# Two layers of cross-attention, routed experts and self-attention

A Trainium2 kernel in raw Bass, and a series of changes to it. Each change is traced through the code, then its result is given.

Each engine runs its own instruction stream inside one block, and every dependency between engines is a hand-placed semaphore count. SP and Pool issue the DMAs. PE works in the PSUM tensors `qm`, `ts` and `wk`, and the two banks of `wk` are handed out by the `JOBS` list, with `job_mm` counting results made and `job_act` and `job_dve` counting results taken. Pool builds the constants and raises `const` once per step, so that names such as `C_VST` stand for positions in that sequence. In the setup of layer 0, PE puts key and value products into banks of `ts` and counts them with `kv_mm`; VectorE's `take_k(0)` and `take_v(0)` evacuate them, and PE waits for `vst_ready` and `kparts_ready` before `cross_attention("A")`.

## The inputs

The reference program's inputs, by name, type and shape:

~~~text
x: float32 [2, 512, 128]
ctx_1024: float32 [2, 77, 128]
mask_Bx1xSxS2_ik1: int32 [2, 1, 512, 77]
g_xattn: float32 [2]
g_ffn: float32 [2]
L0_xattn_Wq: float32 [128, 128]
L0_xattn_bq: float32 [128]
L0_xattn_Wk: float32 [128, 128]
L0_xattn_bk: float32 [128]
L0_xattn_Wv: float32 [128, 128]
L0_xattn_bv: float32 [128]
L0_xattn_Wo: float32 [128, 128]
L0_xattn_bo: float32 [128]
L0_ffn_router_w: float32 [128, 8]
L0_ffn_w1: float32 [8, 128, 512]
L0_ffn_b1: float32 [8, 512]
L0_ffn_w2: float32 [8, 512, 128]
L0_ffn_b2: float32 [8, 128]
L0_ffn_sw1: float32 [128, 512]
L0_ffn_sb1: float32 [512]
L0_ffn_sw2: float32 [512, 128]
L0_ffn_sb2: float32 [128]
L1_xattn_Wv: float32 [128, 128]
L1_xattn_Wk: float32 [128, 128]
L1_xattn_Wq: float32 [128, 128]
L1_xattn_Wo: float32 [128, 128]
L1_xattn_bo: float32 [128]
L1_ffn_router_prob: float32 [4, 256, 4]
L1_ffn_norm_w: float32 [128]
L1_ffn_norm_b: float32 [128]
L1_ffn_q_w: float32 [128, 128]
L1_ffn_q_b: float32 [128]
L1_ffn_k_w: float32 [128, 128]
L1_ffn_k_b: float32 [128]
L1_ffn_v_w: float32 [128, 128]
L1_ffn_v_b: float32 [128]
L1_ffn_o_w: float32 [128, 128]
L1_ffn_o_b: float32 [128]
~~~

## The kernel

This version passes the check below. Parts that the changes do not touch are left out, as marked.

~~~python
from contextlib import ExitStack
import numpy as np
import concourse.bass as bass
from concourse import mybir
F32 = mybir.dt.float32
BF16 = mybir.dt.bfloat16
I32 = mybir.dt.int32
U32 = mybir.dt.uint32
ALU = mybir.AluOpType
ACT = mybir.ActivationFunctionType
AX = mybir.AxisListType
P = 128
B = 2
S = 512
D = 128
NT = B * S // P
TB = S // P
H = 16
DH = D // H
NK = 77
E = 8
F = 512
FC = F // P
CAP = 320
SLOTS = E * CAP
ST = SLOTS // P
NTOK = B * S
ROW = D + 1
H2 = 8
DH2 = D // H2
EPS = 1e-5
SHARED_SCALE = 0.1
BIG = float(2.0 ** 100)
NONE = 4096.0
FEPS = float(np.finfo(np.float32).eps)
QROW = NK
MROW = QROW + 6 * DH
MROW2 = 6 * DH2
QPART = (0, 0, 0, 1, 1, 2)
KPART = (0, 1, 2, 0, 1, 0)
HEADS_OF_WEIGHT = {"L0_xattn_Wq": H, "L0_xattn_Wk": H, "L1_xattn_Wq": H, "L1_xattn_Wk": H, "L1_ffn_q_w": 8, "L1_ffn_k_w": 8}
HEADS_OF = [H2 >> e for e in range(TB)]
NQ = [P * sum(h < n for n in HEADS_OF) for h in range(H2)]
PACKS = [[(0, 0), (1, 512), (4, 896)], [(2, 0), (3, 256), (5, 512), (6, 640), (7, 768)]]
PACK_W = [1024, 896]
PACK_AT = [0, 1024]
# ... lines 47 to 49 left out
O_AT = [[(0, 0)], [(1, 0), (4, 3 * P)], [(2, 0), (5, 2 * P), (6, 3 * P)], [(3, 0), (7, 2 * P)]]
WEIGHTS = ["L0_xattn_Wq", "L0_xattn_Wk", "L0_xattn_Wv", "L0_xattn_Wo",
           "L1_xattn_Wq", "L1_xattn_Wk", "L1_xattn_Wv", "L1_xattn_Wo",
           "L1_ffn_q_w", "L1_ffn_k_w", "L1_ffn_v_w", "L1_ffn_o_w"]
QK_ROWS = [("L0_xattn_bq", "L0_xattn_bk"), ("L1_ffn_q_b", "L1_ffn_k_b")]
ROWS = [("L0_ffn_b1", E * FC), ("L0_ffn_sb1", FC), ("L1_ffn_norm_w", 1), ("L1_ffn_norm_b", 1)]
ROW_AT = {"L0_xattn_bq": 0, "L0_xattn_bk": 1}
# ... lines 57 to 60 left out
NROWS = _n - 2
ROW_AT["L1_ffn_q_b"], ROW_AT["L1_ffn_k_b"] = _n, _n + 1
NCOLS = _n + 2
BC = ["L0_xattn_bv", "L0_xattn_bo", "L0_ffn_sb2", "L1_xattn_bo", "L1_ffn_v_b", "L1_ffn_o_b"]
BC_AT = {name: i for i, name in enumerate(BC)}
def work_jobs():
    jobs = []
    def add(who, *names):
        jobs.extend((name, who) for name in names)
# ... lines 70 to 99 left out
JOBS = work_jobs()
JOB = {name: n for n, (name, _) in enumerate(JOBS)}
def taken(n):
    who = JOBS[n][1]
    return who, sum(1 for _, w in JOBS[:n + 1] if w == who)
LN = {(L, b): 2 * i + b for i, L in enumerate("ABCD") for b in range(B)}
XI = {("A", 0): 0, ("A", 1): 1, ("C", 0): 2, ("C", 1): 3, ("D", 0): 4, ("D", 1): 5}
O_N = {(L, b, k): 4 * i + 2 * b + k + 1 for i, L in enumerate("AC") for b in range(B) for k in range(2)}
QM_UNITS = {"A": 16, "C": 16, "D": len(QM2)}
T_UNITS = 8
LEAD = 4
T_AFTER = {"A": (9, 11, 13, 15), "C": (9, 11, 13, 15), "D": (8, 10, 12, 14)}
def qm_index(L, b, u):
    before = {"A": 0, "C": 32, "D": 64}[L]
    return before + b * QM_UNITS[L] + u
def t_index(L, b, u):
    return ({"A": 0, "C": 2, "D": 4}[L] + b) * T_UNITS + u
def build(nc, a, out):
    with ExitStack() as ctx:
        def sb(name, shape, dt=F32):
            return ctx.enter_context(nc.sbuf_tensor(name, shape, dt))
        def sem(name):
            return ctx.enter_context(nc.semaphore(name))
        def dram(name, shape, dt):
            return nc.dram_tensor(name, shape, dt, kind="Internal").ap()
        qm = ctx.enter_context(nc.psum_tensor("qm", [P, 2, 512], F32))
        ts = ctx.enter_context(nc.psum_tensor("ts", [P, 4, 512], F32))
        wk = ctx.enter_context(nc.psum_tensor("wk", [P, 2, 512], F32))
# ... lines 128 to 244 left out
        qparts_ready, k2parts_ready, kpad = sem("qparts_ready"), sem("k2parts_ready"), sem("kpad")
        qst_in = [sem(f"qst_in{i}") for i in range(6)]
        k2st_in = [sem(f"k2st_in{i}") for i in range(2)]
        nst_in = [sem(f"nst_in{i}") for i in range(6)]
# ... lines 249 to 262 left out
        out_sem = sem("out_sem")
        def done(*name):
            who, value = taken(JOB[name])
            return (job_dve if who == "dve" else job_act), value
        norm_w, norm_b = (col[:, ROW_AT[n]:ROW_AT[n] + 1] for n in ("L1_ffn_norm_w", "L1_ffn_norm_b"))
        EV_WEIGHTS, EV_SOME0, EV_CONTEXT, EV_MASK, EV_SOME1 = range(1, 6)
        def q_bank(L, b, u):
            n = qm_index(L, b, u)
            if b == 1 and u > T_AFTER[L][0] - 2:
                return qm[:, n % 2, :], 2
            return (qm if n % 4 < 2 else ts)[:, n % 4, :], 4
        def o_banks(b, k):
            return ts[:, 0:2, :] if b == 1 and k == 1 else qm[:, 0:2, :]
        def q_parts(L, b):
            return parts[1 if L != "D" and b == 1 else 0]
        C_IDENT, C_HALF, C_IDENTB, C_ONES, C_KST, C_KID, C_VST, C_KST1, C_TRI, C_IOTA, C_SIDX, C_KST2 = range(2, 14)
        x_dram = a["x"].rearrange("b (t p) d -> p b t d", p=P)
        out_dram = out.rearrange("b (t p) d -> p b t d", p=P)
        block = ctx.enter_context(nc.Block())
        @block.sync
        def _(sp):
            def bcast(name):
                return a[name].partition_broadcast(P)
            def row(name):
                src = a[name]
                src = src.rearrange("e (c p) -> (e c) p", p=D) if len(src.shape) == 2 else src.rearrange("(c p) -> c p", p=D)
                at = ROW_AT[name] - 2
                return rows[at:at + dict(ROWS)[name], :], src
            def weights(g):
                for i in range(4 * g, 4 * g + 4):
                    sp.dma_start(wn[:, i, :], a[WEIGHTS[i]]).then_inc(w_in[g], 16)
            def k_ones(L):
                for b in range(B):
                    sp.dma_start(kst[MROW:MROW + 3, L, :, b, 0:NK], onesb[0:3, 0:NK].unsqueeze(1).broadcast_to([3, H, NK])).then_inc(kst_in[L], 16)
            def k_stack(L):
                sp.wait_ge(kparts_ready, L + 1)
                for j, part in enumerate(KPART):
                    sp.dma_start(kst[QROW + DH * j:QROW + DH * j + DH, L, :, :, :].rearrange("p h b k -> p h (b k)"),
                                 kparts[L][:, part, :, :].rearrange("p b k -> p (b k)")).then_inc(kst_in[L], 16)
            def q_stack(L, b):
                i = XI[L, b]
                dh, nh, row0 = (DH2, H2, 0) if L == "D" else (DH, H, QROW)
                for part in range(3):
                    sp.wait_ge(qparts_ready, 3 * i + part + 1)
                    for j in (j for j in range(6) if QPART[j] == part):
                        sp.dma_start(qst[row0 + dh * j:row0 + dh * j + dh, b, 0:nh, :], q_parts(L, b)[:, part, :]).then_inc(qst_in[i], 16)
            def k2_stack(b):
                for part in range(3):
                    sp.wait_ge(k2parts_ready, 3 * b + part + 1)
                    for j in (j for j in range(6) if KPART[j] == part):
                        sp.dma_start(kst2[DH2 * j:DH2 * j + DH2, b, :, :], parts[1][:, part, :]).then_inc(k2st_in[b], 16)
            def max_rows(L, b):
                i = XI[L, b]
                nh = H2 if L == "D" else H
                row = MROW2 if L == "D" else MROW
                sp.wait_ge(*done("nT", L, b))
                sp.dma_start(qst[row:row + 3, b, 0:nh, :], nsT[0:3 * nh, :]).then_inc(nst_in[i], 16)
            sp.dma_start(x[:, 0:TB, :], x_dram[:, 0]).then_inc(x_in[0], 16)
            sp.dma_start(mask_i[:, :, :], a["mask_Bx1xSxS2_ik1"].rearrange("b o (t p) k -> p (b o t) k", p=P)).then_inc(mask_in, 16)
            weights(0)
            sp.dma_start(ctx_sb[:, :, :], a["ctx_1024"].rearrange("b k d -> k b d")).then_inc(ctx_in, 16)
            for j, name in enumerate(QK_ROWS[0]):
                sp.dma_start(qk_rows[j:j + 1, 0, :], a[name].rearrange("(c p) -> c p", p=D)).then_inc(rows_in, 16)
            sp.dma_start(x[:, TB:NT, :], x_dram[:, 1]).then_inc(x_in[1], 16)
            for i, name in enumerate(BC[:2]):
                sp.dma_start(bc[:, BC_AT[name], :], bcast(name)).then_inc(bc_in, 16)
            weights(1)
            sp.wait_ge(const, C_KST)
            k_ones(0)
            for j, name in enumerate(QK_ROWS[1]):
                sp.dma_start(qk_rows[j:j + 1, 1, :], a[name].rearrange("(c p) -> c p", p=D)).then_inc(rows3_in, 16)
            k_stack(0)
            q_stack("A", 0)
            q_stack("A", 1)
            sp.dma_start(gates_in[:, 0:2], bcast("g_xattn")).then_inc(gate_in, 16)
            sp.dma_start(gates_in[:, 2:4], bcast("g_ffn")).then_inc(gate_in, 16)
            weights(2)
            for name, _ in ROWS:
                sp.dma_start(*row(name)).then_inc(rows2_in, 16)
            max_rows("A", 0)
            for name in BC[2:]:
                sp.dma_start(bc[:, BC_AT[name], :], bcast(name)).then_inc(bc2_in, 16)
            sp.wait_ge(const, C_KST1)
            k_ones(1)
            sp.dma_start(rw[:, :], a["L0_ffn_router_w"]).then_inc(moe_in[0], 16)
            sp.dma_start(sw1[:, :], a["L0_ffn_sw1"]).then_inc(moe_in[0], 16)
            sp.dma_start(sw2[:, :, :], a["L0_ffn_sw2"].rearrange("(c p) h -> p c h", p=P)).then_inc(moe_in[0], 16)
            max_rows("A", 1)
            k_stack(1)
            for e in range(E):
                sp.dma_start(w1[:, e, :], a["L0_ffn_w1"][e]).then_inc(moe_in[1], 16)
                sp.dma_start(w2[:, e, :, :], a["L0_ffn_w2"][e].rearrange("(c p) h -> p c h", p=P)).then_inc(moe_in[2], 16)
            sp.dma_start(b2[:, :, :], bcast("L0_ffn_b2")).then_inc(moe_in[2], 16)
            sp.wait_ge(fill_src, 1)
            sp.dma_start(xs_d.rearrange("(i p) r -> p i r", p=P), fill[:, :].unsqueeze(1).broadcast_to([P, ST, ROW])).then_inc(fill_xs, 16)
            sp.dma_start(y_d.rearrange("(c t p) d -> p (c t) d", p=P, t=NT), fill[:, 0:D].unsqueeze(1).broadcast_to([P, 2 * NT, D])).then_inc(fill_y, 16)
            sp.wait_ge(scat, 16 * 2 * NT)
            xs_v = xs_d.rearrange("(i p) r -> p i r", p=P)
# ... lines 361 to 365 left out
            for b in range(B):
                for c in range(2):
                    t = slice(TB * b, TB * b + TB)
                    sp.dma_start(y12[:, c, t, :], y_v[:, c, t, :]).then_inc(y_in[b], 16)
            for b in range(B):
# ... lines 371 to 383 left out
        def _(pool):
            n_own = [0]
            def own(ins):
                n_own[0] += 1
                ins.then_inc(pol, 1)
                pool.wait_ge(pol, n_own[0])
            pool.memset(ident[:, :], 0.0).then_inc(const, 1)
            pool.wait_ge(const, 1)
            pool.affine_select(out=ident[:, :], in_=ident[:, :], compare_op=ALU.not_equal, fill=1.0, base=0,
                               pattern=[[-1, P]], channel_multiplier=1).then_inc(const, 1)
            pool.memset(half[:, :], -0.5).then_inc(const, 1)
            pool.wait_ge(const, C_IDENT)
            pool.tensor_copy(identb[:, :], ident[:, :]).then_inc(const, 1)
            pool.memset(onesb[:, :], 1.0).then_inc(const, 1)
            def pow_rstd(L, b):
                n = 2 if L == "D" else 1
                pool.wait_ge(var_ready, LN[L, b] + 1)
                pool.tensor_tensor(rstd[:, b, 0:n, :], ve[:, b, 0:n, :],
                                   half[:, 0:n * TB].rearrange("p (n t) -> p n t", n=n), ALU.pow).then_inc(rstd_ready, 1)
            pool.wait_ge(const, C_HALF)
            pow_rstd("A", 0)
            pool.memset(kst[:, 0, :, :, :].rearrange("p h b k -> p (h b k)").bitcast(U32), 0).then_inc(const, 1)
            pow_rstd("A", 1)
            def mask_rows(b):
                c = slice(S * b, S * b + S)
                pool.dma_start(qst[0:NK, b, :, :], mnegT[:, c].unsqueeze(1).broadcast_to([NK, H, S])).then_inc(mask_rows_in[b], 16)
            pool.wait_ge(setup_ev, EV_MASK)
            mask_rows(0)
            pool.wait_ge(const, C_KST)
            kid = kst[0:NK, 0, :, :, 0:NK].rearrange("p h b k -> p (h b) k")
            pool.affine_select(out=kid, in_=kid, compare_op=ALU.not_equal, fill=BIG, base=0,
                               pattern=[[0, H * B], [-1, NK]], channel_multiplier=1).then_inc(const, 1)
            for L in range(2):
                own(pool.memset(vst[L][:, :, :, :], 0.0))
            for L in range(2):
                m = pool.memset(vst[L][0:NK, :, :, DH:DH + 1], 1.0)
                if L == 0:
                    own(m)
            m.then_inc(const, 1)
            pool.memset(kst[:, 1, :, :, :].rearrange("p h b k -> p (h b k)").bitcast(U32), 0).then_inc(const, 1)
            pool.affine_select(out=trib[:, :], in_=onesb[:, :], compare_op=ALU.is_gt, fill=0.0, base=0,
                               pattern=[[1, P]], channel_multiplier=-1).then_inc(const, 1)
            pool.wait_ge(qst_in[XI["A", 0]], 96)
            mask_rows(1)
            pool.memset(fill[:, 0:D], 0.0)
            pool.memset(fill[:, D:ROW], NONE).then_inc(fill_src, 1)
            own(pool.iota(iota8i[:, :, :], pattern=[[0, NT], [1, E]], base=-E, channel_multiplier=0))
            own(pool.tensor_copy(iota8[:, :, :], iota8i[:, :, :]))
            own(pool.iota(toki[:, :], pattern=[[P, NT]], base=0, channel_multiplier=1))
            pool.tensor_copy(xn[:, :, D], toki[:, :]).then_inc(const, 1)
            own(pool.iota(sidx_i[:, :], pattern=[[0, ST // 5], [P, 5]], base=0, channel_multiplier=1))
            own(pool.tensor_copy(sidx[:, :], sidx_i[:, :]))
            own(pool.tensor_scalar(sidx_t[:, :], sidx[:, :], float(CAP), float(-CAP), ALU.is_ge, ALU.mult))
            pool.tensor_tensor(sidx[:, :], sidx[:, :], sidx_t[:, :], ALU.add).then_inc(const, 1)
            def x_bias(L, b, row, x_ready, value):
                pool.wait_ge(x_ready, value)
                t = slice(TB * b, TB * b + TB)
                pool.tensor_tensor(xb[:, t, :], x[:, t, :], bc[:, row, :].unsqueeze(1).broadcast_to([P, TB, D]),
                                   ALU.add).then_inc(xb_ready, 1)
            pool.wait_ge(rows3_in, 32)
            pool.tensor_copy(qk_perm[:, 1, :].rearrange("c (d h) -> c h d", h=H2),
                             qk_rows[:, 1, :].rearrange("c (h d) -> c h d", h=H2)).then_inc(perm_ready[1], 1)
            pool.wait_ge(bc_in, 32)
            pool.wait_ge(bc2_in, 16 * (len(BC) - 2))
# ... lines 448 to 478 left out
            own(pool.memset(vst2[:, :, :, :, DH2:DH2 + 1], 1.0))
            pool.memset(kst2[MROW2:MROW2 + 3, :, :, :], 1.0).then_inc(const, 1)
            pool.wait_ge(const, C_KST2)
            for b in range(B):
                pool.wait_ge(*done("q", "C", b))
# ... lines 484 to 499 left out
        def _(pe):
            def wait_bank(n):
                if n >= 2:
                    who, value = taken(n - 2)
                    pe.wait_ge(job_dve if who == "dve" else job_act, value)
                return wk[:, n % 2, :]
            def transposes_x(L, b):
                w = wait_bank(JOB["xT", L, b])
                for t in range(TB):
                    pe.wait_ge(xn_ready, TB * LN[L, b] + t + 1)
                    m = pe.transpose(w[:, P * t:P * t + P], xn[:, TB * b + t, 0:D], ident[:, :])
                m.then_inc(job_mm, 1)
            def x_cols(b, t=None):
                return xT[:, S * b:S * b + S] if t is None else xT[:, S * b + P * t:S * b + P * t + P]
            def wait_taken(name):
                pe.wait_ge(*done(*name))
            def project_q(L, b):
                w = wait_bank(JOB["q", L, b])
                wait_taken(("xT", L, b))
                pe.matmul(w, wT[:, 0 if L == "A" else 4, :], x_cols(b), start=True, stop=True).then_inc(job_mm, 1)
            def project_d(b, name):
                w = wait_bank(JOB[name, "D", b])
                wait_taken(("xT", "D", b))
                if name == "v":
                    for t in range(TB):
                        m = pe.matmul(w[:, P * t:P * t + P], x_cols(b, t), wT[:, 10, :], start=True, stop=True)
                else:
                    m = pe.matmul(w, wT[:, 8 if name == "q" else 9, :], x_cols(b), start=True, stop=True)
                m.then_inc(job_mm, 1)
            def scores_q(L, b, u):
# ... lines 530 to 533 left out
                if u == 0:
                    pe.wait_ge(qst_in[XI[L, b]], 96)
                    if L == "A":
                        pe.wait_ge(mask_rows_in[b], 16)
                        pe.wait_ge(kst_in[0], 16 * 8)
                        pe.wait_ge(const, C_KID)
                    if L == "C":
                        pe.wait_ge(kst_in[1], 16 * 8)
                    if L == "D":
                        pe.wait_ge(k2st_in[b], 96)
                        pe.wait_ge(const, C_KST2)
                if L == "D":
                    e, h = QM2[u]
# ... lines 547 to 555 left out
            def transposes_max(L, b):
                nh = 3 * (H2 if L == "D" else H)
                w = wait_bank(JOB["nT", L, b])
                pe.wait_ge(nsp_ready, XI[L, b] + 1)
                wb = w.bitcast(BF16)
                src = nsp[:, :, :, :].rearrange("p t s h -> p (t s h)")
                for t in range(TB):
                    m = pe.transpose(wb[0:nh, P * t:P * t + P], src[:, nh * t:nh * t + nh], identb[:, :])
                m.then_inc(job_mm, 1)
            def scores_t(L, b, u):
                n = t_index(L, b, u)
                if u == 0:
                    pe.wait_ge(nst_in[XI[L, b]], 16)
                if b == 0 and u < 2:
                    pe.wait_ge(qm_max, qm_index(L, 1, T_AFTER[L][0] - 2) + 1)
# ... lines 571 to 584 left out
            def values(L, b, g):
                w = wait_bank(JOB["pv", L, b, g])
                if b == 0 and g == 0:
                    pe.wait_ge(vst_ready, 2)
                pe.wait_ge(t_exp, t_index(L, b, 2 * g + 1) + 1)
                for j in range(4):
                    h = 4 * g + j
                    m = pe.matmul(w[32 * j:32 * j + 32, :], vst[0 if L == "A" else 1][:, b, h, :], pr[:, h, :],
                                  start=True, stop=True)
                m.then_inc(job_mm, 1)
            def values_d(b, kt):
                bank = wk[:, JOB["pv", "D", 0] % 2, :] if b == 0 else qm[:, 0, :]
                if kt == 0:
                    if b == 0:
                        wait_bank(JOB["pv", "D", 0])
                    wait_taken(("v", "D", b))
                pe.wait_ge(t_exp, t_index("D", b, 2 * kt + 1) + 1)
# ... lines 602 to 612 left out
            def token_major(L, b, k):
                wait_taken(("pv", L, b, 2 * k + 1))
                if (b, k) in ((0, 1), (1, 0)):
                    pe.wait_ge(o_taken, O_N[L, b, k] - 1)
                for i in range(2):
                    for t in range(TB):
                        m = pe.transpose(o_banks(b, k)[:, i, P * t:P * t + P], oT[:, 2 * k + i, P * t:P * t + P], ident[:, :])
                m.then_inc(o_mm, 1)
            def channel_major(L, b):
                w = wait_bank(JOB["onT", L, b])
                pe.wait_ge(o_taken, O_N[L, b, 1])
                for t in range(TB):
                    m = pe.transpose(w[:, P * t:P * t + P], on[:, t, :], ident[:, :])
                m.then_inc(job_mm, 1)
            def project_out(L, b):
                w = wait_bank(JOB["y", L, b])
                wait_taken(("onT", L, b))
                for t in range(TB):
                    m = pe.matmul(w[:, P * t:P * t + P], onT[:, P * t:P * t + P], wT[:, 3 if L == "A" else 7, :],
                                  start=True, stop=True)
                m.then_inc(job_mm, 1)
            def token_major_d(b):
                w = wait_bank(JOB["oT", "D", b, 0])
                if b == 0:
                    wait_taken(("pv", "D", 0))
# ... lines 638 to 643 left out
            def channel_major_d(b):
                w = wait_bank(JOB["onT", "D", b])
                wait_taken(("oT", "D", b, 0))
                for e in range(TB):
                    n = D >> e
                    m = pe.transpose(w[0:n, P * e:P * e + P], on[:, e, 0:n], ident[:, :])
                m.then_inc(job_mm, 1)
            def project_out_d(b):
                w = wait_bank(JOB["y", "D", b])
                wait_taken(("onT", "D", b))
                for e in range(TB):
                    n = D >> e
                    m = pe.matmul(w[:, P * e:P * e + n], onT[0:n, P * e:P * e + P], wT[0:n, 11, 0:n], start=True, stop=True)
                m.then_inc(job_mm, 1)
            def later_weights():
                for g in (1, 2):
                    w = wait_bank(JOB["weights", g])
                    pe.wait_ge(w_in[g], 64)
                    for i in range(4):
                        m = pe.transpose(w[:, P * i:P * i + P], wn[:, 4 * g + i, :], ident[:, :])
                    m.then_inc(job_mm, 1)
                w = wait_bank(JOB["columns",])
                pe.wait_ge(rows2_in, 16 * len(ROWS))
                pe.wait_ge(perm_ready[1], 1)
                pe.transpose(w[:, 2:2 + NROWS], rows[:, :], ident[0:NROWS, 0:NROWS])
                pe.transpose(w[:, 2 + NROWS:NCOLS], qk_perm[:, 1, :], ident[0:2, 0:2]).then_inc(job_mm, 1)
            def logits(b):
                w = wait_bank(JOB["logits", b])
                wait_taken(("xT", "B", b))
                if b == 0:
                    pe.wait_ge(moe_in[0], 48)
                for t in range(TB):
                    m = pe.matmul(w[:, E * t:E * t + E], x_cols(b, t), rw[:, :], start=True, stop=True)
                m.then_inc(job_mm, 1)
            def positions(c):
                w = wait_bank(JOB["pos", c])
                pe.wait_ge(hot_ready, c + 1)
                chosen = hotb[:, c, :, :].rearrange("p t e -> p (t e)")
# ... lines 682 to 689 left out
            def key_product(k_out, layer):
                return pe.matmul(k_out, wT[:, 4 * layer + 1, :], ctxT[:, :], start=True, stop=True)
            def value_products(v_out, layer):
                for b in range(B):
                    m = pe.matmul(v_out[:, P * b:P * b + P], ctxT[:, NK * b:NK * b + NK], wT[:, 4 * layer + 2, :],
                                  start=True, stop=True)
                return m
            def some_rows(b, bank):
                pe.wait_ge(some_ready, 1)
                for t in range(TB):
                    tt = TB * b + t
                    m = pe.matmul(bank[:, P * t:P * t + P], some_b[:, tt:tt + 1].broadcast_to([P, P]), identb[:, :], start=True, stop=True)
                m.then_inc(setup_mm, 1)
            def keys_and_values_c():
                w = wait_bank(JOB["kv", "C"])
                wait_taken(("weights", 1))
                key_product(w[:, 0:B * NK], 1)
                value_products(w[0:NK, 2 * P:4 * P], 1).then_inc(job_mm, 1)
            def scores_and_maxima(L):
                for u in range(QM_UNITS[L]):
# ... lines 710 to 723 left out
            def cross_attention(L):
# ... lines 725 to 749 left out
                channel_major(L, 1)
            pe.wait_ge(const, C_IDENT)
            pe.wait_ge(w_in[0], 64)
            for i in range(4):
                m = pe.transpose(ts[:, 0, P * i:P * i + P], wn[:, i, :], ident[:, :])
            m.then_inc(setup_mm, 1)
            pe.wait_ge(const, C_IDENTB)
            some_rows(0, qm[:, 1, :])
            pe.wait_ge(perm_ready[0], 1)
            pe.wait_ge(ctx_in, 16)
            pe.transpose(ts[:, 1, 0:2], qk_perm[:, 0, :], ident[0:2, 0:2])
            for b in range(B):
                m = pe.transpose(ts[:, 1, P + NK * b:P + NK * b + NK], ctx_sb[:, b, :], ident[0:NK, 0:NK])
            m.then_inc(setup_mm, 1)
            transposes_x("A", 0)
            pe.wait_ge(setup_ev, EV_CONTEXT)
            key_product(ts[:, 2, 0:B * NK], 0).then_inc(kv_mm, 1)
            project_q("A", 0)
            pe.wait_ge(mneg_ready, 1)
            for t in range(NT):
                m = pe.transpose(qm[:, 0, :].bitcast(BF16)[0:NK, P * t:P * t + P], mneg[:, t, :], identb[:, :])
            m.then_inc(setup_mm, 1)
            value_products(ts[0:NK, 1, 2 * P:4 * P], 0).then_inc(kv_mm, 1)
            transposes_x("A", 1)
            some_rows(1, ts[:, 3, :])
            project_q("A", 1)
            pe.wait_ge(setup_ev, EV_SOME1)
            pe.wait_ge(vst_ready, 2)
            pe.wait_ge(kparts_ready, 1)
            cross_attention("A")
            project_out("A", 1)
            logits(0)
            transposes_x("B", 1)
            logits(1)
            def hidden(n, lhs, rhs, width):
                if n >= 4:
                    pe.wait_ge(hid_act, n - 3)
                elif n == 0:
                    pe.wait_ge(t_exp, t_index("A", 1, T_UNITS - 1) + 1)
                pe.matmul(ts[:, n % 4, 0:width], lhs, rhs, start=True, stop=True).then_inc(hid_mm, 1)
            for c in range(FC):
                for b in range(B):
# ... lines 792 to 803 left out
            for n in range(ST // 4):
                w = wait_bank(JOB["xg", n])
                pe.wait_ge(xg_in[n], 16)
                for j in range(4):
                    m = pe.transpose(w[:, P * j:P * j + P], xg[:, 4 * n + j, 0:D], ident[:, :])
                m.then_inc(job_mm, 1)
            def expert_hidden(e):
                if e == 0:
                    pe.wait_ge(moe_in[1], 16 * E)
                who, value = taken(JOB["xg", (CAP * (e + 1) - 1) // 512])
                pe.wait_ge(job_act, value)
                for c in range(FC):
                    hidden(2 * FC + FC * e + c, w1[:, e, P * c:P * c + P], xgT[:, CAP * e:CAP * e + CAP], CAP)
# ... lines 817 to 875 left out
        def _(act):
            def job(name):
                n = JOB[name]
                act.wait_ge(job_mm, n + 1)
                return wk[:, n % 2, :]
            def take_weights(g, w):
                nh = HEADS_OF_WEIGHT[WEIGHTS[4 * g]]
                act.activation(wT[:, 4 * g:4 * g + 2, :].rearrange("p i (d h) -> p i h d", h=nh),
                               w[:, 0:2 * P].rearrange("p (i h d) -> p i h d", i=2, h=nh), ACT.Copy)
                return act.activation(wT[:, 4 * g + 2:4 * g + 4, :].rearrange("p i d -> p (i d)"), w[:, 2 * P:4 * P], ACT.Copy)
# ... lines 886 to 897 left out
            def take_onT(L, b):
                act.activation(onT[:, :], job(("onT", L, b)), ACT.Copy).then_inc(job_act, 1)
            def take_qk(L, b, name):
                w = job((name, L, b))
                if name == "q":
# ... lines 903 to 907 left out
                    else:
                        act.wait_ge(qst_in[XI[{("C", 0): ("A", 0), ("D", 0): ("C", 0), ("D", 1): ("D", 0)}[L, b]]], 96)
                else:
                    dst, high, ready, before = kf2, parts[1][:, 0, :], k2parts_ready, 3 * b
                    scale, bias = float(D) ** -0.5, bk2[:, 0:1]
                    if b == 0:
                        act.wait_ge(bk2_ready, 1)
                    act.wait_ge(qst_in[XI["C", 1]] if b == 0 else k2st_in[0], 96)
                if before > 0:
                    act.wait_ge(ready, before)
# ... lines 918 to 923 left out
            def exps(L, b, u):
# ... lines 925 to 927 left out
                if L == "D":
                    kt, k = u // 2, u % 2
                    if b == 1 and u % 2 == 0:
                        if kt < TB - 1:
                            act.wait_ge(pr_used, kt + 1)
                        else:
                            act.wait_ge(job_mm, JOB["pv", L, 0] + 1)
                    act.activation(pr2[:, kt, PACK_AT[k]:PACK_AT[k] + PACK_W[k]], src[:, 0:PACK_W[k]], ACT.Exp).then_inc(t_exp, 1)
                else:
                    if b == 1 and u % 2 == 0:
                        act.wait_ge(job_mm, JOB["pv", L, 0, u // 2] + 1)
                    act.activation(pr[:, 2 * u:2 * u + 2, :].rearrange("p h n -> p (h n)"), src, ACT.Exp).then_inc(t_exp, 1)
            act.wait_ge(setup_mm, 1)
            take_weights(0, ts[:, 0, :]).then_inc(setup_ev, 1)
            act.wait_ge(setup_mm, 2)
            act.activation(someB[:, 0:S], qm[:, 1, :], ACT.Copy).then_inc(setup_ev, 1)
            act.wait_ge(setup_mm, 3)
            act.activation(ctxT[:, :], ts[:, 1, P:P + B * NK], ACT.Copy)
            act.activation(col[:, 0:2], ts[:, 1, 0:2], ACT.Copy).then_inc(setup_ev, 1)
            take_xT("A", 0)
            act.wait_ge(setup_mm, 4)
            act.activation(mnegT[:, :], qm[:, 0, :].bitcast(BF16)[0:NK, :], ACT.Copy).then_inc(setup_ev, 1)
            take_xT("A", 1)
            act.wait_ge(setup_mm, 5)
            act.activation(someB[:, S:2 * S], ts[:, 3, :], ACT.Copy).then_inc(setup_ev, 1)
            act.wait_ge(gate_in, 32)
            act.activation(tg[:, :], gates_in[:, :], ACT.Tanh).then_inc(tg_ready, 1)
            for g in (1, 2):
                take_weights(g, job(("weights", g))).then_inc(job_act, 1)
            act.activation(col[:, 2:NCOLS], job(("columns",))[:, 2:NCOLS], ACT.Copy).then_inc(job_act, 1)
            def attention(L):
                for b in range(B):
                    for u in range(T_UNITS):
                        exps(L, b, u)
# ... lines 962 to 967 left out
            for n in range(2 * FC):
                c, b = n // 2, n % 2
                act.wait_ge(hid_mm, n + 1)
                k = ROW_AT["L0_ffn_sb1"] + c
                act.activation(hs[:, c, S * b:S * b + S], ts[:, n % 4, :], ACT.Silu, bias=col[:, k:k + 1]).then_inc(hid_act, 1)
            for n in range(ST // 4):
                w = job(("xg", n))
                act.activation(xgT[:, 512 * n:512 * n + 512], w, ACT.Copy).then_inc(job_act, 1)
            for e in range(E):
# ... lines 977 to 979 left out
                for c in range(FC):
                    n = 2 * FC + FC * e + c
                    act.wait_ge(hid_mm, n + 1)
                    k = ROW_AT["L0_ffn_b1"] + FC * e + c
                    act.activation(he[:, e % 3, c, :], ts[:, n % 4, 0:CAP], ACT.Silu, bias=col[:, k:k + 1]).then_inc(hid_act, 1)
            for b in range(B):
                take_xT("C", b)
# ... lines 987 to 997 left out
        def _(v):
            n_own = [0]
            def own(ins):
                n_own[0] += 1
                ins.then_inc(dve, 1)
                v.wait_ge(dve, n_own[0])
            def job(name):
                n = JOB[name]
                v.wait_ge(job_mm, n + 1)
                return wk[:, n % 2, :]
# ... lines 1008 to 1017 left out
            def norm(L, b):
                v.wait_ge(rstd_ready, LN[L, b] + 1)
                for t in range(TB):
                    v.tensor_scalar(xn[:, TB * b + t, 0:D], x[:, TB * b + t, :], mv[:, b, t, 0:1],
                                    rstd[:, b, 1 if L == "D" else 0, t:t + 1], ALU.subtract, ALU.mult).then_inc(xn_ready, 1)
            def split3(src, rest, dst, ready, before=None):
                def part(ins, s):
                    if before is None:
                        own(ins)
                    else:
                        ins.then_inc(ready, 1)
                        v.wait_ge(ready, before + s + 1)
                part(v.tensor_copy(dst[0], src), 0)
                own(v.tensor_tensor(rest, src, dst[0], ALU.subtract))
                part(v.tensor_copy(dst[1], rest), 1)
                v.tensor_tensor(dst[2], rest, dst[1], ALU.subtract).then_inc(ready, 1)
            def take_q(L, b):
                i = XI[L, b]
                w = job(("q", L, b))
                v.wait_ge(setup_ev, EV_CONTEXT if b == 0 else EV_SOME1)
                k = ROW_AT["L0_xattn_bq"]
                v.scalar_tensor_tensor(qf[:, :], w, col[:, k:k + 1], someB[:, S * b:S * b + S], ALU.add, ALU.mult).then_inc(job_dve, 1)
                v.wait_ge(*done("q", L, b))
                split3(qf[:, :], qr[:, :], [q_parts(L, b)[:, s, :] for s in range(3)], qparts_ready, 3 * i)
            def split_rest(L, b, name):
                src, dst, ready, before = ((qf[:, :], q_parts(L, b), qparts_ready, 3 * XI[L, b]) if name == "q" else
                                           (kf2, parts[1], k2parts_ready, 3 * b))
                v.wait_ge(ready, before + 1)
                own(v.tensor_tensor(qr[:, :], src, dst[:, 0, :], ALU.subtract))
                v.tensor_copy(dst[:, 1, :], qr[:, :]).then_inc(ready, 1)
                v.wait_ge(ready, before + 2)
                v.tensor_tensor(dst[:, 2, :], qr[:, :], dst[:, 1, :], ALU.subtract).then_inc(ready, 1)
                v.wait_ge(ready, before + 3)
            def take_v2(b):
                w = job(("v", "D", b))
                v.tensor_tensor(vst2[:, b, :, :, 0:DH2], w.rearrange("p (t h d) -> p t h d", t=TB, d=DH2),
                                bc[:, BC_AT["L1_ffn_v_b"], :].rearrange("p (h d) -> p h d", d=DH2).unsqueeze(1).broadcast_to([P, TB, H2, DH2]),
                                ALU.add).then_inc(job_dve, 1)
# ... lines 1056 to 1077 left out
            def take_nT(L, b):
                i = XI[L, b]
                nh = H2 if L == "D" else H
                if i >= 1:
                    v.wait_ge(nst_in[i - 1], 16)
                w = job(("nT", L, b))
                v.tensor_copy(nsT[0:3 * nh, :], w.bitcast(BF16)[0:3 * nh, 0:S]).then_inc(job_dve, 1)
# ... lines 1085 to 1096 left out
            def take_onT(L, b):
                w = job(("onT", L, b))
                if L == "D":
                    for e in range(TB):
                        n = D >> e
                        m = v.tensor_copy(onT[0:n, P * e:P * e + P], w[0:n, P * e:P * e + P])
                    m.then_inc(job_dve, 1)
                else:
                    v.tensor_copy(onT[:, :], w).then_inc(job_dve, 1)
# ... lines 1106 to 1118 left out
            def divide_d(b):
# ... lines 1120 to 1123 left out
                for n0, k, dst in ((0, 8, on[:, 0:2, 0:64].rearrange("p t (j d) -> p t j d", d=DH2)),
# ... lines 1125 to 1131 left out
                    else:
                        by = by.unsqueeze(2)
                    m = v.tensor_tensor(dst, src, by.broadcast_to([P] + ([2, 4] if k == 8 else [k]) + [DH2]), ALU.mult)
                m.then_inc(job_dve, 1)
            def residual(L, b):
# ... lines 1137 to 1143 left out
                else:
                    g = 0 if L == "A" else 1
                    t = slice(TB * b, TB * b + TB)
                    m = v.scalar_tensor_tensor(x[:, t, :].rearrange("p t d -> p (t d)"), w, tg[:, g:g + 1],
                                               xb[:, t, :].rearrange("p t d -> p (t d)"), ALU.mult, ALU.add)
                m.then_inc(job_dve, 1)
                v.wait_ge(*done("y", L, b))
            def take_k(L):
                k_in = (ts[:, 2, :] if L == 0 else wk[:, JOB["kv", "C"] % 2, :])[:, 0:B * NK]
                k = ROW_AT["L0_xattn_bk"]
                if L == 1:
                    v.wait_ge(qst_in[XI["A", 1]], 96)
                    v.memset(kparts[1][:, :, :, NK:P], 0.0).then_inc(kpad, 1)
                v.wait_ge(kpad, L + 1)
                if L == 0:
                    v.wait_ge(kv_mm, 1)
                    own(v.tensor_scalar(kf[:, :], k_in, col[:, k:k + 1], float(DH) ** -0.5, ALU.add, ALU.mult))
                else:
                    v.wait_ge(job_mm, JOB["kv", "C"] + 1)
                    own(v.tensor_scalar(kf[:, :], k_in, float(DH) ** -0.5, None, ALU.mult))
                split3(kf[:, :].rearrange("p (b k) -> p b k", b=B), kr[:, :].rearrange("p (b k) -> p b k", b=B),
                       [kparts[L][:, s, :, 0:NK] for s in range(3)], kparts_ready)
            def take_v(L):
                v_in = (ts[0:NK, 1, :] if L == 0 else wk[0:NK, JOB["kv", "C"] % 2, :])[:, 2 * P:4 * P]
                v.wait_ge(const, C_VST)
                if L == 0:
                    v.wait_ge(kv_mm, 2)
                    v.wait_ge(bc_in, 32)
                for b in range(B):
                    src = v_in[:, P * b:P * b + P].rearrange("p (h d) -> p h d", d=DH)
                    dst = vst[L][0:NK, b, :, 0:DH]
                    if L == 0:
                        bv = bc[0:NK, BC_AT["L0_xattn_bv"], :].rearrange("p (h d) -> p h d", d=DH)
                        m = v.tensor_tensor(dst, src, bv, ALU.add)
                        m.then_inc(vst_ready, 1)
                    elif b == 0:
                        v.tensor_copy(dst, src)
                    else:
                        v.tensor_copy(dst, src).then_inc(job_dve, 1)
# ... lines 1183 to 1203 left out
            def take_logits(b):
                w = job(("logits", b))
                lv = w[:, 0:TB * E].rearrange("p (t e) -> p t e", e=E)
                t = slice(TB * b, TB * b + TB)
                own(v.tensor_reduce(best[:, t], lv, AX.X, ALU.max))
                v.tensor_tensor(lg[:, t, :], lv, best[:, t].unsqueeze(2).broadcast_to([P, TB, E]), ALU.subtract).then_inc(job_dve, 1)
            def cross_attention(L, following):
                maxima(L)
# ... lines 1212 to 1235 left out
            v.tensor_copy(qk_perm[:, 0, :].rearrange("c (d h) -> c h d", h=H),
                          qk_rows[:, 0, :].rearrange("c (h d) -> c h d", h=H)).then_inc(perm_ready[0], 1)
            norm("A", 0)
            own(v.tensor_scalar(none[:, :], some[:, :], -1.0, 1.0, ALU.mult, ALU.add))
# ... lines 1240 to 1253 left out
            wide = lambda t: t.unsqueeze(2).broadcast_to([P, NT, E])
            v.wait_ge(const, C_SIDX)
            take_logits(1)
            v.wait_ge(ex_ready, 1)
# ... lines 1258 to 1260 left out
            def choose(src, c):
                own(v.tensor_reduce(g12[:, c, :], src, AX.X, ALU.max))
                own(v.tensor_tensor(cand[:, :, :], src, wide(g12[:, c, :]), ALU.is_equal))
                own(v.tensor_tensor(cand[:, :, :], cand[:, :, :], iota8[:, :, :], ALU.mult))
                own(v.tensor_reduce(first[:, :], cand[:, :, :], AX.X, ALU.min))
                v.tensor_tensor(hotb[:, c, :, :], iota8[:, :, :], wide(first[:, :]), ALU.is_equal).then_inc(hot_ready, 1)
                v.tensor_tensor(hot[:, c, :, :], iota8[:, :, :], wide(first[:, :]), ALU.is_equal)
                own(v.tensor_scalar(s12[:, c, :], first[:, :], float(CAP), float(CAP * E), ALU.mult, ALU.add))
            def slots(c):
# ... lines 1270 to 1276 left out
                else:
                    v.tensor_tensor(rt[:, c, :, :], wv, n1[:, :].unsqueeze(1).broadcast_to([P, NT, E]), ALU.add).then_inc(job_dve, 1)
                    v.wait_ge(*done("pos", 1))
                    own(v.tensor_tensor(rt[:, c, :, :], rt[:, c, :, :], hot[:, c, :, :], ALU.mult))
# ... lines 1281 to 1361 left out
INS = ["x", "ctx_1024", "mask_Bx1xSxS2_ik1", "g_xattn", "g_ffn", "L0_xattn_Wq", "L0_xattn_bq", "L0_xattn_Wk",
# ... lines 1363 to 1366 left out
def kernel(**inputs):
# ... lines 1368 to 1371 left out
    for name in INS:
        arr = np.ascontiguousarray(inputs[name])
        arrays[f"in_{name}"] = arr
        args[name] = nc.dram_tensor(f"in_{name}", arr.shape, mybir.dt.from_np(arr.dtype), kind="ExternalInput").ap()
    out = nc.dram_tensor("out_x", (B, S, D), F32, kind="ExternalOutput").ap()
# ... lines 1377 to 1380 left out
~~~

## The check

Each version is built for the chip and then run in the instruction-level simulator with its race detector on. The run must end, and the outputs must be finite and agree with the reference within bounds. A version can fail by a data race (a PSUM bank conflict among them), a semaphore race, a deadlock, NaN or inf, wrong values, a read of memory that it has not written, or a refusal by the build. The simulator fills memory that was never written with NaN and refuses most reads of bytes that still belong to an earlier tile.

## Change 1, to the kernel above

~~~diff
--- before.py
+++ after.py
@@ -773,6 +773,7 @@
             transposes_x("A", 1)
             some_rows(1, ts[:, 3, :])
             project_q("A", 1)
+            value_products(ts[0:NK, 2, 2 * P:4 * P], 0).then_inc(kv_mm, 1)
             pe.wait_ge(setup_ev, EV_SOME1)
             pe.wait_ge(vst_ready, 2)
             pe.wait_ge(kparts_ready, 1)
@@ -1164,7 +1165,7 @@
                 split3(kf[:, :].rearrange("p (b k) -> p b k", b=B), kr[:, :].rearrange("p (b k) -> p b k", b=B),
                        [kparts[L][:, s, :, 0:NK] for s in range(3)], kparts_ready)
             def take_v(L):
-                v_in = (ts[0:NK, 1, :] if L == 0 else wk[0:NK, JOB["kv", "C"] % 2, :])[:, 2 * P:4 * P]
+                v_in = (ts[0:NK, 2, :] if L == 0 else wk[0:NK, JOB["kv", "C"] % 2, :])[:, 2 * P:4 * P]
                 v.wait_ge(const, C_VST)
                 if L == 0:
                     v.wait_ge(kv_mm, 2)
~~~

The change adds a second layer-0 `value_products` call, into `ts[0:NK, 2, 2 * P:4 * P]` after `project_q("A", 1)`, and makes `take_v(0)` read that bank. Two things are to be checked: whether the PE's write into bank 2 of `ts` is ordered against `take_k(0)` reading the keys there, and whether `kv_mm` reaching 2 implies that the values `take_v(0)` reads have been written.

`key_product(ts[:, 2, 0:B * NK], 0)` raises `kv_mm` to 1 and fills columns 0 to 153 of bank 2; `take_k(0)` reads them after `v.wait_ge(kv_mm, 1)`. The PE wait that names its result, `pe.wait_ge(kparts_ready, 1)`, stands below the added call. This place need not be settled, because the second one fails whatever order holds here.

The call into `ts[0:NK, 1, 2 * P:4 * P]` is still there and raises `kv_mm` from 1 to 2. The added call follows `transposes_x("A", 1)`, `some_rows(1, ts[:, 3, :])` and `project_q("A", 1)`, nine PE instructions and their waits later, and raises it to 3. `take_v(0)` still has `v.wait_ge(kv_mm, 2)`.

So the bank 1 products release VectorE, which now reads columns 256 to 511 of bank 2. Ahead of the added call the only write to that bank is the key product, which ends at column 153. The other waits in `take_v(0)`, on `const` and `bc_in`, concern Pool and SP. Nothing holds the read back until the added call has written, and a read that comes first meets PSUM columns that nothing has written.

Verdict: it reads memory that it has not written, or goes out of bounds.

Result: the version read memory that it had not written, or went out of bounds.

~~~text
RuntimeError: Attempt to read data for psum tensor ts (id: 2) accessed memory that's uninitialized
~~~

## Change 2, to the kernel above

This one passes the check and is taken as given; a later change starts from it.

~~~diff
--- before.py
+++ after.py
@@ -275,7 +275,7 @@
             return ts[:, 0:2, :] if b == 1 and k == 1 else qm[:, 0:2, :]
         def q_parts(L, b):
             return parts[1 if L != "D" and b == 1 else 0]
-        C_IDENT, C_HALF, C_IDENTB, C_ONES, C_KST, C_KID, C_VST, C_KST1, C_TRI, C_IOTA, C_SIDX, C_KST2 = range(2, 14)
+        C_IDENT, C_HALF, C_IDENTB, C_ONES, C_KST, C_KID, C_KST1, C_TRI, C_VST, C_IOTA, C_SIDX, C_KST2 = range(2, 14)
         x_dram = a["x"].rearrange("b (t p) d -> p b t d", p=P)
         out_dram = out.rearrange("b (t p) d -> p b t d", p=P)
         block = ctx.enter_context(nc.Block())
@@ -294,6 +294,9 @@
             def k_ones(L):
                 for b in range(B):
                     sp.dma_start(kst[MROW:MROW + 3, L, :, b, 0:NK], onesb[0:3, 0:NK].unsqueeze(1).broadcast_to([3, H, NK])).then_inc(kst_in[L], 16)
+            def mask_rows(b):
+                c = slice(S * b, S * b + S)
+                sp.dma_start(qst[0:NK, b, :, :], mnegT[:, c].unsqueeze(1).broadcast_to([NK, H, S])).then_inc(mask_rows_in[b], 16)
             def k_stack(L):
                 sp.wait_ge(kparts_ready, L + 1)
                 for j, part in enumerate(KPART):
@@ -326,17 +329,20 @@
             sp.dma_start(x[:, TB:NT, :], x_dram[:, 1]).then_inc(x_in[1], 16)
             for i, name in enumerate(BC[:2]):
                 sp.dma_start(bc[:, BC_AT[name], :], bcast(name)).then_inc(bc_in, 16)
-            weights(1)
             sp.wait_ge(const, C_KST)
             k_ones(0)
-            for j, name in enumerate(QK_ROWS[1]):
-                sp.dma_start(qk_rows[j:j + 1, 1, :], a[name].rearrange("(c p) -> c p", p=D)).then_inc(rows3_in, 16)
             k_stack(0)
+            sp.wait_ge(setup_ev, EV_MASK)
+            mask_rows(0)
             q_stack("A", 0)
+            mask_rows(1)
             q_stack("A", 1)
             sp.dma_start(gates_in[:, 0:2], bcast("g_xattn")).then_inc(gate_in, 16)
             sp.dma_start(gates_in[:, 2:4], bcast("g_ffn")).then_inc(gate_in, 16)
+            weights(1)
             weights(2)
+            for j, name in enumerate(QK_ROWS[1]):
+                sp.dma_start(qk_rows[j:j + 1, 1, :], a[name].rearrange("(c p) -> c p", p=D)).then_inc(rows3_in, 16)
             for name, _ in ROWS:
                 sp.dma_start(*row(name)).then_inc(rows2_in, 16)
             max_rows("A", 0)
@@ -404,15 +410,13 @@
             pow_rstd("A", 0)
             pool.memset(kst[:, 0, :, :, :].rearrange("p h b k -> p (h b k)").bitcast(U32), 0).then_inc(const, 1)
             pow_rstd("A", 1)
-            def mask_rows(b):
-                c = slice(S * b, S * b + S)
-                pool.dma_start(qst[0:NK, b, :, :], mnegT[:, c].unsqueeze(1).broadcast_to([NK, H, S])).then_inc(mask_rows_in[b], 16)
-            pool.wait_ge(setup_ev, EV_MASK)
-            mask_rows(0)
             pool.wait_ge(const, C_KST)
             kid = kst[0:NK, 0, :, :, 0:NK].rearrange("p h b k -> p (h b) k")
             pool.affine_select(out=kid, in_=kid, compare_op=ALU.not_equal, fill=BIG, base=0,
                                pattern=[[0, H * B], [-1, NK]], channel_multiplier=1).then_inc(const, 1)
+            pool.memset(kst[:, 1, :, :, :].rearrange("p h b k -> p (h b k)").bitcast(U32), 0).then_inc(const, 1)
+            pool.affine_select(out=trib[:, :], in_=onesb[:, :], compare_op=ALU.is_gt, fill=0.0, base=0,
+                               pattern=[[1, P]], channel_multiplier=-1).then_inc(const, 1)
             for L in range(2):
                 own(pool.memset(vst[L][:, :, :, :], 0.0))
             for L in range(2):
@@ -420,11 +424,6 @@
                 if L == 0:
                     own(m)
             m.then_inc(const, 1)
-            pool.memset(kst[:, 1, :, :, :].rearrange("p h b k -> p (h b k)").bitcast(U32), 0).then_inc(const, 1)
-            pool.affine_select(out=trib[:, :], in_=onesb[:, :], compare_op=ALU.is_gt, fill=0.0, base=0,
-                               pattern=[[1, P]], channel_multiplier=-1).then_inc(const, 1)
-            pool.wait_ge(qst_in[XI["A", 0]], 96)
-            mask_rows(1)
             pool.memset(fill[:, 0:D], 0.0)
             pool.memset(fill[:, D:ROW], NONE).then_inc(fill_src, 1)
             own(pool.iota(iota8i[:, :, :], pattern=[[0, NT], [1, E]], base=-E, channel_multiplier=0))
@@ -769,10 +768,10 @@
             for t in range(NT):
                 m = pe.transpose(qm[:, 0, :].bitcast(BF16)[0:NK, P * t:P * t + P], mneg[:, t, :], identb[:, :])
             m.then_inc(setup_mm, 1)
-            value_products(ts[0:NK, 1, 2 * P:4 * P], 0).then_inc(kv_mm, 1)
             transposes_x("A", 1)
             some_rows(1, ts[:, 3, :])
             project_q("A", 1)
+            value_products(ts[0:NK, 2, 2 * P:4 * P], 0).then_inc(kv_mm, 1)
             pe.wait_ge(setup_ev, EV_SOME1)
             pe.wait_ge(vst_ready, 2)
             pe.wait_ge(kparts_ready, 1)
@@ -1164,7 +1163,7 @@
                 split3(kf[:, :].rearrange("p (b k) -> p b k", b=B), kr[:, :].rearrange("p (b k) -> p b k", b=B),
                        [kparts[L][:, s, :, 0:NK] for s in range(3)], kparts_ready)
             def take_v(L):
-                v_in = (ts[0:NK, 1, :] if L == 0 else wk[0:NK, JOB["kv", "C"] % 2, :])[:, 2 * P:4 * P]
+                v_in = (ts[0:NK, 2, :] if L == 0 else wk[0:NK, JOB["kv", "C"] % 2, :])[:, 2 * P:4 * P]
                 v.wait_ge(const, C_VST)
                 if L == 0:
                     v.wait_ge(kv_mm, 2)
~~~

## Change 3, on top of change 2

~~~diff
--- before.py
+++ after.py
@@ -768,6 +768,7 @@
             for t in range(NT):
                 m = pe.transpose(qm[:, 0, :].bitcast(BF16)[0:NK, P * t:P * t + P], mneg[:, t, :], identb[:, :])
             m.then_inc(setup_mm, 1)
+            value_products(ts[0:NK, 1, 2 * P:4 * P], 0).then_inc(kv_mm, 1)
             transposes_x("A", 1)
             some_rows(1, ts[:, 3, :])
             project_q("A", 1)
~~~

The change adds a layer-0 `value_products` call into `ts[0:NK, 1, 2 * P:4 * P]`, incrementing `kv_mm`, before `transposes_x("A", 1)`, and keeps the later call into bank 2. Two things are to be checked: whether `kv_mm` reaching 2 implies that the bank `take_v(0)` reads has been written, and whether the write into bank 1 follows ScalarE's reads of `ts[:, 1, :]`.

In the version it starts from, `kv_mm` has two increments: the key product into bank 2, then the values into `ts[0:NK, 2, 2 * P:4 * P]` after `project_q("A", 1)`. The added call stands between them, so it takes the count from 1 to 2 and the bank 2 values take it to 3. `take_v(0)` reads `ts[0:NK, 2, :]` after `v.wait_ge(kv_mm, 2)`, which the bank 1 products now satisfy. Its waits on `const` and `bc_in` say nothing of PE, and `pe.wait_ge(vst_ready, 2)` follows the bank 2 write.

Bank 1 itself is safe. ScalarE's copies out of `ts[:, 1, :]` raise `setup_ev` to `EV_CONTEXT`, and PE waits for that before `key_product`, ahead of the added call.

What remains is PE writing and VectorE reading bank 2 of `ts` on partitions 0 to 76 with no order between them. The Trainium skill's page "PSUM — Partial Sum Buffer" states that two engines on one bank and quadrant are not arbitrated. This is a data race.

Verdict: it fails with a data race.

Result: the version failed with a data race.

~~~text
PsumBankConflict: PSUM bank conflict (core 0): DVE READ(ts) and the earlier PE WRITE(ts) both use PSUM bank 4, partitions 0-31, and nothing orders them: the earlier instruction is PE instruction #38 and engine DVE is only synchronized with PE instructions through #27. Two engines may not access one 2048-byte PSUM bank within the same 32-partition quadrant at the same time, reads included and whether or not their bytes overlap (here partitions 0-76 on PE and 0-76 on DVE): the bank is one single-ported RAM per partition and the hardware does not arbitrate. On trn2 the NEFF runs to completion and NRT reports TRAINIUM_NC_ERROR_TYPE_PSUM_COLLISION (NRT_EXEC_COMPLETED_WITH_ERR, code 1004), a colliding read can return corrupted data and a colliding Activation or DVE write is mostly dropped; measured for every pairing of a PE write, an Activation read or write and a DVE read or write in one block, clean across quadrants and across banks. Order the two with a semaphore wait, or put them on different banks. (neuron-cc's scheduler fences such pairs, in a pass concourse does not run; Tile serializes the accesses to each PSUM bank.)
[cut]
~~~

## Change 4, to the kernel above

~~~diff
--- before.py
+++ after.py
@@ -275,7 +275,7 @@
             return ts[:, 0:2, :] if b == 1 and k == 1 else qm[:, 0:2, :]
         def q_parts(L, b):
             return parts[1 if L != "D" and b == 1 else 0]
-        C_IDENT, C_HALF, C_IDENTB, C_ONES, C_KST, C_KID, C_VST, C_KST1, C_TRI, C_IOTA, C_SIDX, C_KST2 = range(2, 14)
+        C_IDENT, C_HALF, C_IDENTB, C_ONES, C_KST, C_KID, C_KST1, C_TRI, C_VST, C_IOTA, C_SIDX, C_KST2 = range(2, 14)
         x_dram = a["x"].rearrange("b (t p) d -> p b t d", p=P)
         out_dram = out.rearrange("b (t p) d -> p b t d", p=P)
         block = ctx.enter_context(nc.Block())
~~~

The change renumbers `C_VST`, `C_KST1` and `C_TRI`, leaving the order of Pool's increments of `const` as it was. Two things are to be checked: whether `const` reaching `C_VST` never depends on a result that follows `take_v(0)`, and whether `const` reaching `C_KST1` implies that the memset of `kst[:, 1, :, :, :]` is complete before `k_ones(1)` writes there.

Pool's eighth increment of `const` follows the `vst` ones, the ninth is the memset of `kst[:, 1, :, :, :]`, and the tenth is the `affine_select` into `trib`. `C_VST` moves from 8 to 10, `C_KST1` from 9 to 8, `C_TRI` from 10 to 9. No Pool wait lies between the eighth and the tenth; `pool.wait_ge(qst_in[XI["A", 0]], 96)` comes after both. Reaching 10 needs no result that reaching 8 did not.

`sp.wait_ge(const, C_KST1)` at 8 does not itself cover the ninth step. SP, however, first runs `max_rows("A", 0)`, which waits for `done("nT", "A", 0)`. The PE stream ahead of `cross_attention("A")` holds no `transposes_max`, so that job follows `pe.wait_ge(vst_ready, 2)`. Both `vst_ready` increments come from `take_v(0)`, behind `v.wait_ge(const, C_VST)` at 10. The memset is thus complete before `k_ones(1)` writes.

The PE stream ahead of that `vst_ready` wait does not read `trib`, and any PE read after it has the tenth step behind it.

Verdict: it passes the check.

Result: the version passed the check.
